# A change to a kernel

A Trainium2 kernel in raw Bass. Each change is traced through the code before it is run; then its result is given, and at the end why.

## The inputs

From the reference program:

~~~python
kernel_name = 'mk_gnn_resnorm_d4_gnn_r8_1d0580'
~~~

The reference program's inputs, by name, type and shape:

~~~text
x: float32 [6250, 64]
src: int32 [206250]
dst: int32 [206250]
edge_attr_16: float32 [206250, 16]
edge_attr_32: float32 [206250, 32]
L0_gnn_W1: float32 [160, 64]
L0_gnn_b1: float32 [64]
L0_gnn_W2: float32 [64, 64]
L0_gnn_b2: float32 [64]
L1_gnn_W_l: float32 [64, 64]
L1_gnn_b_l: float32 [64]
L1_gnn_W_r: float32 [64, 64]
L1_gnn_b_r: float32 [64]
L1_gnn_W_e: float32 [16, 64]
L1_gnn_att: float32 [4, 16]
L1_gnn_bias: float32 [64]
L1_gnn_gamma: float32 [64]
L1_gnn_beta: float32 [64]
L2_gnn_W: float32 [64, 64]
L2_gnn_a: float32 [128]
~~~

## The kernel

This version passes the check below. Parts that the changes do not touch are left out, as marked.

~~~python
import numpy as np
import concourse.bass as bass
from concourse import mybir
from contextlib import ExitStack
F32 = mybir.dt.float32
BF16 = mybir.dt.bfloat16
I32 = mybir.dt.int32
ALU = mybir.AluOpType
ACT = mybir.ActivationFunctionType
AX = mybir.AxisListType.X
P = 128
N = 6250
# ... lines 13 to 15 left out
B = 7
Q = 4
# ... lines 18 to 77 left out
class Batch:
# ... lines 79 to 89 left out
    def exists(self):
        return not isinstance(self.n, int) or 0 <= self.n < NB
    def used(self, back=0):
        return self.n + 1 - back
    def landed(self, dmas=1):
        return (self.turn + 1) * (16 * dmas)
# ... lines 96 to 102 left out
        return self.turn * (16 * dmas)
def wait(eng, sem, count):
    if not isinstance(count, int) or count > 0:
        eng.wait_ge(sem, count)
def over_batches(first, step):
    for n in range(first, NB + 3):
        step(Batch(0, n))
def bc(ap, axis, shape):
    return ap.unsqueeze(axis).to_broadcast(shape)
def load_windows(nc, eng, L, S, win, win_in, b, tiles):
    _, bases = nc.values_load_multi_w_load_instructions(
        S["base_row"][0:1, bass.ds(b.n * B + tiles[0], len(tiles))], engines=[eng.engine], min_val=0, max_val=N,
        skip_runtime_bounds_check_because="they are destinations, which lie in 0..N")
    for j, base in zip(tiles, bases):
        eng.dma_start(win[:, b.q, j, :], L.window_table[bass.ds(base, P), :]).then_inc(win_in[b.q], 16)
def state_of(S, M):
    return S["masks"][:, :, :, :].rearrange("p r a e -> p (r a e)")[0:M, 0:NTP]
def top_of(S, M):
    return S["masks"][:, :, :, :].rearrange("p r a e -> p (r a e)")[0:M, NTP:2 * NTP]
def tail_turns(groups, arrays):
    first = groups[0][0]
    return [(to, (rows, c), (n - first) * B, k, j0, min(512 // k, B - j0)) for to, rows in arrays
            for c, (n, k) in enumerate(groups) for j0 in range(0, B, 512 // k)]
def widen(v, L, wide, tails):
    k, c = wide.shape[0], D // L.heads
    tops = tails[:, :, L.msg:L.row]
    v.tensor_copy(wide[:, :, 0:D].rearrange("n b (h c) -> n b h c", c=c), bc(tops, 3, [k, B, L.heads, c]))
    return v.tensor_copy(wide[:, :, D:L.msg], tops)
def edge_pass(nc, L, S, hist):
    soft = L.heads > 0
    H = L.heads
    ax = L.attr
    sums_after = 2 if soft else 1
    groups = {0: [], 32: [(0, 4), (4, 3)], 16: [(0, 7)]}[ax]
    ctx = ExitStack()
    with ctx:
        def sb(name, shape, dt=F32):
            return ctx.enter_context(nc.sbuf_tensor(f"{L.name}_{name}", shape, dt))
        def pb(name, shape):
            return ctx.enter_context(nc.psum_tensor(f"{L.name}_{name}", shape, F32))
        def sem(name):
            return ctx.enter_context(nc.semaphore(f"{L.name}_{name}"))
        G = sb("G", [P, GQ, B * L.gathered])
        rel = sb("rel", [P, Q, B * P], BF16)
        same = sb("same", [P, Q, B, P])
        out_rows = sb("out_rows", [P, Q, B * L.row])
        Gv = G[:].rearrange("p q (b w) -> p q b w", b=B)
        outv = out_rows[:].rearrange("p q (b w) -> p q b w", b=B)
        relv = rel[:].rearrange("p q (b e) -> p q b e", b=B)
        sums = [pb(f"sums{n}", [P, 512]) for n in range(2)]
        in_psum = pb("in_psum", [P, 2 * 512])
        assert CONSTS % 2 == 0 and CONSTS // 2 <= 2 * 512 - D
        consts, att_of = in_psum[:, 0:CONSTS // 2].bitcast(BF16), in_psum[:, 2 * 512 - D:2 * 512]
        rel_of, lane_of, lanes_of = (consts[:, o:o + w] for o, w in ((0, NT), (LANES, 1), (LANES, D // 2)))
        steps2_of = consts[:, STEPS2:CONSTS].rearrange("p (e k) -> p e k", k=K2)
        if L.window:
            hot = sb("hot", [P, Q, B, P], L.win_dt)
            win = sb("win", [P, Q, B, L.parts * L.window], L.win_dt)
            z = [pb(f"z{n}", [P, 512]) for n in range(2)]
            zs = sb("zs", [P, Q, B * L.window])
            act_out = sb("act_out", [P, Q, B * L.window]) if soft else zs
        if ax:
            attrT = sb("attrT", [P, 2, FOUR, len(groups), P])
        if soft:
            logits = sb("logits", [P, Q, B * H]) if H > 1 else act_out
            edges = sb("edges", [B * H, Q, 2, P])
            segmax = sb("segmax", [B * H, Q, P])
            diff = sb("diff", [P, Q, B * H])
            msg = sb("msg", [P, Q, B, L.msg])
            mb_cols = B * H + B * H % 2
            max_at = B * L.window + B * L.window % 2
            turned_at = [zb[:, 512 - P:512] for zb in z] if max_at + mb_cols + B * H <= 512 - P else [pb("turned_ps", [P, P])] * 2
            lt_in = [bank[0:B * H, :] for bank in turned_at]
            max_in = [zb[:, max_at:max_at + mb_cols] for zb in z]
            weight_in = [zb[:, max_at + mb_cols:max_at + mb_cols + B * H] for zb in z]
        if hist:
            count_ps = pb("count_ps", [P, 512])
            one_bf, ones_row = sb("one_bf", [P, 1], BF16), sb("ones_row", [1, P], BF16)
            step_edges, step_node = sb("step_edges", [P, SB]), sb("step_node", [P, SB])
            step_hi, step_lo, whole = sb("step_hi", [P, SB]), sb("step_lo", [P, SB]), sb("whole", [P, SB], I32)
            step_in = sb("step_in", [SB, P])
            step_run = sb("step_run", [SB, P])
            step_last = sb("step_last", [SB, P])
            step_carry = sb("step_carry", [P, SB + 1])
            first_tile = sb("first_tile", [1, SB], I32)
            ranks = Rank(nc, ctx, S, count_ps)
            minus_steps = sb("minus_steps", [1, SB], BF16)
            minus_lanes = sb("minus_lanes", [1, P], BF16)
            tile_lane = sb("tile_lane", [P, PORTION])
            tile_of = S["work"][:, :, :].rearrange("p k f -> p (k f)")[:, 0:PORTION * P].rearrange("p (b e) -> p b e", e=P)
            scratch = S["masks"][:, :, :, :].rearrange("p r a e -> p (r a e)").bitcast(BF16)
            tile_hot, rho = (scratch[:, a * PORTION * P:(a + 1) * PORTION * P].rearrange("p (b e) -> p b e", e=P)
                             for a in range(2))
        build_from, build_end, per_batch, first_octet = BUILD[L.name]
        block_count = (build_end - build_from) * per_batch
        build_ps = pb("build_ps", [P, 512])
        banks = [build_ps, count_ps] if hist else [build_ps]
        build_of = [bank[:, 0:OCTET * HI].rearrange("p (h e) -> p h e", e=OCTET) for bank in banks]
        assert per_batch % len(banks) == 0
        if per_batch:
            ring = 2 * per_batch
            hots = sb("hots", [P, max(ring * OCTET * (P + HI), PORTION * ROW_W if hist else 0)], BF16)
            hot_src = hots[:, 0:ring * OCTET * P].rearrange("p (q g e k) -> p q g e k", q=ring, g=OCTET // K2, k=K2)
            hot_key = hots[:, ring * OCTET * P:ring * OCTET * (P + HI)].rearrange(
                "p (q g e k) -> p q g e k", q=ring, g=OCTET // K2, k=K2)
            area = hots[:, :].bitcast(F32)
        else:
            area = sb("area", [P, TA])
        if hist:
            node_lo, node_hi = (hots[:, o:o + 2 * OCTET * w].rearrange("p (q e w) -> p q e w", q=2, e=OCTET)
                                for o, w in ((0, P), (2 * OCTET * P, HI)))
            step_rows = hots[:, 0:PORTION * ROW_W].rearrange("p (b w) -> p b w", w=ROW_W)
        work, masks = (S[k] for k in ("work", "masks"))
        work = work[:, :, :].rearrange("p k f -> p (k f)")
        masks = masks[:, :, :, :].rearrange("p r a e -> p (r a e)")
        halves = [whole.bitcast(BF16)[:, 0:HALF_W].rearrange("p (h e) -> p h e", e=P) for whole in (masks, work)]
        M = L.msg
        tail_sums, tail_max = work[0:M, 0:TA], work[0:M, TA:2 * TA]
        state, top = state_of(S, M), top_of(S, M)
        fade, gate = masks[0:M, 0:TA], area[0:M, 0:TA]
        tails = masks[:, 0:2 * B * L.row].rearrange("p (c b w) -> p c b w", c=2, b=B)
        wide = masks[:, NTP:NTP + 2 * B * M].rearrange("p (c b w) -> p c b w", c=2, b=B)
        place = work if soft else masks[:, NTP:2 * NTP]
        carried_rows = place[:, 0:RA * L.row].rearrange("p (r w) -> p r w", r=RA)
        turns = tail_turns(PASS_TAILS, [(tail_sums, tails)] + ([(tail_max, wide)] if soft else []))
        rows_back = [(a, r) for a in ((state, top) if soft else (state,)) for r in range(RA)]
        backs = [rows_back[k:k + 512 // M] for k in range(0, len(rows_back), 512 // M)]
        turns_at = PASS_C + 1
        scan_at = turns_at + len(turns)
        backs_at = scan_at + (3 if soft else 1)
        gathered = [S[f"gathered{q}"] for q in range(GQ)]
        rel_in = [sem(f"rel_in{q}") for q in range(Q // 2)]
        stored = [sem(f"stored{q}") for q in range(Q)]
        placed, att_placed = sem("placed"), sem("att_placed")
        masks_made = sem("masks_made")
        written = sem("written")
        sums_made = sem("sums_made")
        sums_copied = sem("sums_copied")
        z_added = sem("z_added")
        act_done = sem("act_done")
        if L.window:
            win_in = [sem(f"win_in{q}") for q in range(Q)]
            hot_made = sem("hot_made")
# ... lines 246 to 275 left out
        lg_ready = (logits_ready if H > 1 else act_done) if soft else None
# ... lines 277 to 297 left out
        def _(sp):
            def load_rel(r):
                if r.exists() and r.c % 2 == 0:
                    wait(sp, masks_made, r.used(Q - 1))
# ... lines 302 to 304 left out
            def step(i):
# ... lines 306 to 308 left out
                if b.exists():
                    if L.window:
                        wait(sp, z_made, b.used(Q))
                        if ax and b.c % FOUR == 0:
                            wait(sp, z_made, b.used(FOUR + 1))
# ... lines 314 to 316 left out
                        load_windows(nc, sp, L, S, win, win_in, b, range(0, SP_TILES))
                o = i + (-1 - sums_after)
                if o.exists():
                    wait(sp, sums_copied, o.used())
# ... lines 321 to 323 left out
                if o.exists() and builds(o):
# ... lines 325 to 341 left out
                if soft and b.exists():
                    wait(sp, max_ready, b.used(Q))
# ... lines 344 to 352 left out
            def load_tails():
                end = PASS_TAILS[-1][0] + PASS_TAILS[-1][1]
                for n in range(end - Q, end):
                    sp.wait_ge(stored[n % Q], Batch(0, n).landed())
# ... lines 357 to 394 left out
            for n in range(NB - Q, NB):
                sp.wait_ge(stored[n % Q], Batch(0, n).landed())
# ... lines 397 to 402 left out
        def _(pool):
            for n in range(NB):
                b = Batch(0, n)
                wait(pool, z_made, b.used(1 if soft or n < GQ else GQ - 2))
# ... lines 407 to 420 left out
        def _(dve):
            def one_hots(b):
                wait(dve, rel_in[b.q // 2], b.landed())
                wait(dve, z_made, b.used(Q))
                if L.win_dt == BF16:
                    nc.vector.tensor_tensor(
                        hot[:, b.q, :, :].rearrange("p b (a e) -> p (b a) e", e=D // 2),
                        rel[:, b.q, :].rearrange("p (b e) -> p b e", e=D // 2), bc(lanes_of, 1, [P, 4 * B, D // 2]),
                        ALU.is_equal
                    ).then_inc(hot_made, 1)
                else:
                    nc.vector.tensor_tensor(hot[:, b.q, :, :], relv[:, b.q, :, :],
                                            bc(lane_of, 2, [P, B, P]), ALU.is_equal).then_inc(hot_made, 1)
            def same_destination(b):
                wait(dve, rel_in[b.q // 2], b.landed())
                wait(dve, sums_made, b.used(Q))
                nc.vector.tensor_tensor(same[:, b.q, :, :], relv[:, b.q, :, :],
                                        bc(rel_of[:, bass.ds(b.n * B, B)], 2, [P, B, P]),
                                        ALU.is_equal).then_inc(masks_made, 1)
            def add_gathered(b):
                wait(dve, gathered[b.gq], b.rows_landed(L.index))
                wait(dve, z_made, b.used())
                if H == 1:
                    wait(dve, logits_turned, b.used(1))
                if not soft:
                    wait(dve, sums_made, b.used(Q))
# ... lines 447 to 449 left out
                nc.vector.tensor_tensor(total.rearrange("p (b w) -> p b w", w=w),
                                        made.rearrange("p (b w) -> p b w", w=w),
                                        Gv[:, b.gq, :, L.gathered - w:L.gathered], ALU.add).then_inc(z_added, 1)
            def leaky(b):
                wait(dve, below_made, b.used())
                nc.vector.scalar_tensor_tensor(out=act_out[:, b.q, :], in0=zs[:, b.q, :], scalar=1.0 - SLOPE,
                                               in1=z[b.q % 2][:, 0:B * L.window], op0=ALU.mult, op1=ALU.add
                                               ).then_inc(act_done, 1)
            def prefix(b):
                wait(dve, logits_turned, b.used())
                wait(dve, edges_in[b.q], b.landed())
# ... lines 461 to 463 left out
                wait(dve, prefix_done, b.used())
                wait(dve, max_turned, b.used(Q))
                nc.vector.tensor_tensor_scan(segmax[:, b.q, ::-1], edges[:, b.q, 1, ::-1], lt_ps[:, ::-1],
                                             0.0, ALU.add, ALU.max).then_inc(max_ready, 1)
            def heads_dot(b):
                wait(dve, act_done, b.used())
                g4 = act_out[:, b.q, :].rearrange("p (b w) -> p b w", b=B)
                nc.vector.tensor_tensor(zs[:, b.q, :].rearrange("p (b w) -> p b w", b=B), g4,
                                        bc(att_of, 1, [P, B, D]), ALU.mult).then_inc(att_done, 1)
                wait(dve, att_done, b.used())
# ... lines 474 to 476 left out
            def subtract_max(b):
                wait(dve, max_turned, b.used())
                wait(dve, weights_ready, b.used(Q))
# ... lines 480 to 482 left out
            def weigh(b):
                wait(dve, weights_ready, b.used())
                c = D // H
                nc.vector.tensor_tensor(
                    msg[:, b.q, :, 0:D].rearrange("p b (h c) -> p b h c", c=c),
                    Gv[:, b.gq, :, 0:D].rearrange("p b (h c) -> p b h c", c=c),
                    bc(weight_in[(b.q + 1) % 2].rearrange("p (b h) -> p b h", h=H), 3, [P, B, H, c]), ALU.mult
# ... lines 490 to 513 left out
            def step(i):
                if not soft and (i + 1).exists():
                    one_hots(i + 1)
                p, d = i + (-1), i + (-2)
                if soft and d.exists():
                    subtract_max(d)
                if i.exists():
                    add_gathered(i)
                if soft:
                    if d.exists():
                        weigh(d)
                    if i.exists():
                        leaky(i)
                    if p.exists():
                        prefix(p)
                    if i.exists() and H > 1:
                        heads_dot(i)
                if i.exists():
# ... lines 532 to 535 left out
                if i.exists() and builds(i):
                    for k in range(per_batch):
                        build_hots(i, k)
                if soft and (i + 2).exists():
# ... lines 540 to 574 left out
            def build_hots(b, k):
# ... lines 576 to 579 left out
                for hot_of, of_step, w in ((hot_src, S["src_lo"], P), (hot_key, S["keys"], HI)):
                    last = nc.vector.tensor_tensor(
                        hot_of[:, slot(b, k), :, :, :], bc(steps2_of[:, 0:w, :], 1, [P, OCTET // K2, w, K2]),
                        bc(of_step[:, cols].rearrange("p (g k) -> p g k", k=K2), 2, [P, OCTET // K2, w, K2]), ALU.is_equal)
                last.then_inc(hots_made, 1)
            chain = Chain(dve, chain_s) if hist else None
            def step_work(n):
# ... lines 587 to 605 left out
                for h, (k, m) in enumerate(PORTIONS):
                    if n == HOT_AT[h]:
# ... lines 608 to 614 left out
                        v.tensor_tensor(tile_hot[:, 0:m, :], tile_of[:, 0:m, :], bc(tile_lane[:, 0:m], 2, [P, m, P]),
# ... lines 616 to 637 left out
        def _(act):
            def copy_sums(b):
                wait(act, sums_made, b.used())
                wait(act, stored[b.q], b.landed_before())
                act.activation(outv[:, b.q, :, 0:L.msg],
                               sums[b.q % 2][:, 0:B * L.msg].rearrange("p (b w) -> p b w", b=B), ACT.Copy
                               ).then_inc(sums_copied, 1)
            def nonlinear(b):
                wait(act, z_added, b.used())
                if soft:
                    wait(act, logits_ready if H > 1 else act_done, b.used(Q))
                    act.activation(zs[:, b.q, :], z[b.q % 2][:, 0:B * L.window], ACT.Relu, scale=-1.0
                                   ).then_inc(below_made, 1)
                else:
                    wait(act, sums_made, b.used(Q))
                    act.activation(act_out[:, b.q, :], zs[:, b.q, :], ACT.Relu).then_inc(act_done, 1)
            def exponentiate(b):
                wait(act, diff_ready, b.used())
                wait(act, sums_made, b.used(Q))
# ... lines 657 to 664 left out
                at, loops = half_of(b, k)
                h, e = at // HALF_OCTETS, at % HALF_OCTETS * OCTET
                if e == 0:
                    if hist and isinstance(b.n, int):
                        wait(act, edges_summed, len(PORTIONS))
                    if h >= 2:
                        wait(act, blocks_out[h % 2], (loops // 2 + h // 2) * 16)
                act.activation(halves[h % 2][:, :, e:e + OCTET], build_of[at % len(banks)], ACT.Copy).then_inc(blocks_copied, 1)
            def copy_tails(n):
                if 0 <= n - turns_at < len(turns):
                    to, _, t0, k, j0, m = turns[n - turns_at]
                    act.wait_ge(turned, n - turns_at + 1)
                    if n == turns_at and per_batch:
                        act.wait_ge(blocks_out[1], halves_stored(1))
                    act.activation(to[:, t0:t0 + k * B].rearrange("f (n b) -> f b n", b=B)[:, j0:j0 + m, :],
                                   build_ps[0:M, 0:m * k].rearrange("f (b n) -> f b n", b=m), ACT.Copy
                                   ).then_inc(turns_copied, 1)
                if soft and n == scan_at + 1:
                    act.wait_ge(tops_shifted, 1)
                    act.activation(tail_max, tail_max, ACT.Exp)
                    act.activation(fade[:, 1:TA], fade[:, 1:TA], ACT.Exp).then_inc(faded, 1)
                if 0 <= n - backs_at < len(backs):
                    some = backs[n - backs_at]
                    act.wait_ge(back, n - backs_at + 1)
                    for a in (state, top):
                        at = [k for k, (b, _) in enumerate(some) if b is a]
                        if at:
                            part, to = (slice(0, M), slice(0, M)) if a is state else (slice(D, M), slice(M, L.row))
                            k, m, r = at[0], len(at), some[at[0]][1]
                            last = act.activation(
                                carried_rows[:, r:r + m, to],
                                build_ps[:, k * M:(k + m) * M].rearrange("p (r f) -> p r f", r=m)[:, :, part], ACT.Copy)
                    last.then_inc(back_copied, 1)
            def copy_cols(n):
                for h, q, g in step_groups(n):
                    act.wait_ge(groups_made, q + 1)
                    for to, a in ((S["src_lo"][:, q * P:(q + 1) * P], 0), (S["keys"][:, q * P:(q + 1) * P], 1),
                                  (rho[:, g, :], 2)):
                        if h and a == 2:
                            act.wait_ge(tiles_hot, h + 1)
                        act.activation(to, group_cols(q)[:, a * P:(a + 1) * P], ACT.Copy).then_inc(cols_copied, 1)
            def step(i):
                w = i + 2
                if L.window and w.exists():
                    wait(act, z_made, w.used(Q))
                    load_windows(nc, act, L, S, win, win_in, w, range(SP_TILES, B))
                p, d = i + (-1), i + (-2)
                if not soft and d.exists() and builds(d):
                    copy_octet(d, per_batch - 1)
                if soft and d.exists():
                    exponentiate(d)
                if L.window and i.exists():
                    nonlinear(i)
                if soft and d.exists() and builds(d):
                    copy_octet(d, per_batch - 1)
                if p.exists() and builds(p):
                    copy_octet(p, 0)
                if isinstance(i.n, int) and i.n - 1 >= turns_at:
                    copy_tails(i.n - 1)
                old = i + (-1 - sums_after)
                if old.exists():
                    copy_sums(old)
                if p.exists() and builds(p):
                    for k in range(1, per_batch - 1):
                        copy_octet(p, k)
                if hist and isinstance(i.n, int):
                    copy_cols(i.n)
            over_batches(-2, step)
# ... lines 733 to 744 stand in the diff
                for t0, nt in groups or [(0, B)]:
                    if ax:
                        g = groups.index((t0, nt))
                        pe.matmul(z[b.q % 2][:, t0 * w:(t0 + nt) * w], attrT[0:nt * ax, b.four, b.c % FOUR, g, :],
                                  S["attr_w"][ax][0:nt * ax, 0:nt * w], start=True, stop=True)
                    for j in range(t0, t0 + nt):
                        for part in range(L.parts):
                            last = pe.matmul(z[b.q % 2][:, j * w:(j + 1) * w], hot[:, b.q, j, :],
                                             win[:, b.q, j, part * w:(part + 1) * w],
                                             start=not ax and part == 0, stop=True, skip_group_check=True)
                last.then_inc(z_made, 1)
            def turn_max(b):
                wait(pe, max_ready, b.used())
                if isinstance(b.n, int):
                    wait(pe, act_done, min(b.n + 2, NB))
                else:
                    wait(pe, act_done, b.used(-1))
                pe.matmul(max_in[(b.q + 1) % 2], segmax[:, b.q, :], ident[0:B * H, 0:mb_cols], start=True, stop=True
                          ).then_inc(max_turned, 1)
            def turn_logits(b):
                wait(pe, lg_ready, b.used())
                wait(pe, max_ready, b.used(1))
# ... lines 767 to 772 stand in the diff
                elif L.window:
# ... lines 774 to 780 stand in the diff
                    elif L.window:
                        rhs = act_out[:, b.q, j * D:(j + 1) * D]
                    else:
                        rhs = Gv[:, b.gq, j, :]
                    last = pe.matmul(sums[b.q % 2][:, j * L.msg:(j + 1) * L.msg], same[:, b.q, j, :], rhs,
                                     start=True, stop=True)
                last.then_inc(sums_made, 1)
            def sum_edges(n):
                for h, (k, m) in enumerate(PORTIONS):
                    if n == KEYS_AT[h] + 1:
                        pe.wait_ge(keys_made, h + 1)
                        wait(pe, cols_copied, 3 * (k + m))
                        for g in range(m):
                            last = pe.matmul(count_ps[:, k + g:k + g + 1], tile_hot[:, g, :], one_bf[:, :], start=True, stop=True)
                        last.then_inc(edges_summed, 1)
            def count_nodes(n):
                g = n - COUNT_AT - 1
                if 0 <= g < len(COUNT_GROUPS):
                    if g == 0:
                        wait(pe, blocks_copied, block_count)
                    pe.wait_ge(nodes_hot, g + 1)
                    m = COUNT_GROUPS[g][1]
                    for e in range(m):
                        last = pe.matmul(count_ps[0:HI, 0:P], node_hi[:, g % 2, e, :], node_lo[:, g % 2, e, :],
                                         start=g == 0 and e == 0, stop=g == len(COUNT_GROUPS) - 1 and e == m - 1,
                                         skip_group_check=True)
                    last.then_inc(nodes_counted, 1)
                if n == RANK_AT[0]:
                    ranks.sum_rows(pe)
                if n == RANK_AT[2]:
                    ranks.turn(pe)
            def build_octet(b, k):
                if hist and isinstance(b.n, int) and b.n == build_from and k == 0:
                    pe.wait_ge(cols_copied, 3 * SB)
                wait(pe, hots_made, octet(b, k + 1))
                wait(pe, blocks_copied, octet(b, k + 1 - len(banks)))
                if hist and isinstance(b.n, int) and b.n == build_from and k == 1:
                    pe.wait_ge(edges_read, 1)
                to = build_of[half_of(b, k)[0] % len(banks)]
                for e in range(OCTET):
                    g, j = e // K2, e % K2
                    last = pe.matmul(to[:, :, e], hot_src[:, slot(b, k), g, :, j], hot_key[:, slot(b, k), g, :, j],
                                     start=True, stop=True)
                last.then_inc(blocks_made, 1)
            def turn_steps(n):
                if n == 4:
                    pe.wait_ge(step_scanned, 1)
                    pe.transpose(build_ps[:, 0:SB], step_run[:, :], ident[0:SB, 0:SB])
                    pe.matmul(build_ps[:, D:D + SB], step_last[:, :], ident[0:SB, 0:SB], start=True, stop=True
                              ).then_inc(step_turned, 1)
                for h, q, g in step_groups(n):
                    k, m = PORTIONS[h]
                    pe.wait_ge(rows_in, 16 * (k + m))
                    pe.wait_ge(tiles_hot, h + 1)
                    wait(pe, cols_copied, 3 * (q - 1))
                    hot_tiles, to = tile_hot[:, g, :], group_cols(q)
                    pe.matmul(to[:, 0:P], step_rows[:, g, 0:P], hot_tiles, start=True, stop=True)
                    pe.matmul(to[:, P:2 * P], step_rows[:, g, P:2 * P], hot_tiles, start=True, stop=True)
                    pe.matmul(to[:, 2 * P:3 * P], step_rows[:, g, 2 * P:3 * P], hot_tiles, start=True, stop=False)
                    pe.matmul(to[:, 2 * P:3 * P], step_rows[:, g, 3 * P:4 * P], hot_tiles, start=False, stop=False)
                    pe.matmul(to[:, 2 * P:3 * P], ones_row[:, :], minus_lanes[:, :], start=False, stop=False)
                    pe.matmul(to[:, 2 * P:3 * P], ones_row[:, :],
                              minus_steps[:, q:q + 1].to_broadcast([1, P]), start=False, stop=True
                              ).then_inc(groups_made, 1)
            def step(i):
                p = i + (-1)
                if not soft and p.exists() and builds(p):
                    build_octet(p, 0)
                if L.window and (i + 1).exists():
                    make_z(i + 1)
                if p.exists() and builds(p) and per_batch == 4:
                    build_octet(p, 1)
                if soft and p.exists():
                    turn_max(p)
# ... lines 855 to 860 stand in the diff
                if p.exists() and builds(p) and per_batch == 4:
                    build_octet(p, 2)
                if hist and isinstance(i.n, int):
                    if i.n < start:
                        turn_steps(i.n)
                        sum_edges(i.n)
                    count_nodes(i.n)
                if p.exists() and builds(p):
                    build_octet(p, per_batch - 1)
                if isinstance(i.n, int) and i.n >= turns_at:
                    turn_tails(i.n)
            def turn_tails(n):
                if 0 <= n - turns_at < len(turns):
                    _, (rows_in_sbuf, c), _, k, j0, m = turns[n - turns_at]
                    if n == turns_at:
                        pe.wait_ge(tails_in, 16 * len(PASS_TAILS))
                        wait(pe, blocks_copied, block_count)
                    if rows_in_sbuf is wide:
                        pe.wait_ge(wide_made, 1)
                    wait(pe, turns_copied, n - turns_at)
                    for j in range(m):
                        last = pe.transpose(build_ps[0:M, j * k:(j + 1) * k], rows_in_sbuf[0:k, c, j0 + j, 0:M],
                                            ident[0:k, 0:k])
                    last.then_inc(turned, 1)
                if 0 <= n - backs_at < len(backs):
                    pe.wait_ge(scanned, 1)
                    pe.wait_ge(turns_copied, len(turns))
                    wait(pe, back_copied, n - backs_at)
                    for j, (a, r) in enumerate(backs[n - backs_at]):
                        last = pe.transpose(build_ps[:, j * M:(j + 1) * M], a[:, r * P:(r + 1) * P], ident[0:M, 0:M])
                    last.then_inc(back, 1)
            for r in range(RB):
                m = min(P, LANES - r * P)
                pe.transpose(consts[:, r * P:r * P + m], S["rel_bf"][0:m, r, :], S["ident_bf"][0:m, 0:m])
            for k in range(K2):
                o = STEPS2 + k * P
                pe.transpose(consts[:, o:o + P], S["lanes2"][:, k, :], S["ident_bf"][:, :])
            pe.transpose(consts[:, LANES:STEPS2], S["iota"][0:D // 2, :], S["ident_bf"][0:D // 2, 0:D // 2]
                         ).then_inc(placed, 1)
            over_batches(-1, step)
class Chain:
    def __init__(self, eng, sem):
        self.eng, self.sem, self.count = eng, sem, 0
    def __call__(self, instruction):
        instruction.then_inc(self.sem, 1)
        self.count += 1
        self.eng.wait_ge(self.sem, self.count)
def prepare(nc, L, S, A):
    ctx = ExitStack()
    with ctx:
        def sb(name, shape, dt=F32):
            return ctx.enter_context(nc.sbuf_tensor("prep_" + name, shape, dt))
        def sem(name):
            return ctx.enter_context(nc.semaphore("prep_" + name))
        rows = {k: sb(k + "_rows", [P, RB, P], I32) for k in ("src", "dst")}
        f = {k: sb(k + "_f", [P, RB, P]) for k in ("src", "dst", "rel", "hi", "lo")}
        hi_int = sb("hi_int", [P, RB, P], I32)
        rel_bf = S["rel_bf"]
        masks = S["masks"]
        borders = sb("borders", [RB, 2, P], I32)
        next_first = sb("next_first", [RB, P], I32)
        last_before = sb("last_before", [RB, P], I32)
        ends = sb("ends", [RB, P])
        starts = sb("starts", [RB, P])
        one_int = sb("one_int", [1, 2], I32)
        last_a = sb("last_a", [D + HEADS, NT], I32)
        last_b = sb("last_b", [D + HEADS, NT], I32)
        iota_i = sb("iota_i", [P, P], I32)
        lane_i, lane2_i, lane2 = sb("lane_i", [P, 1], I32), sb("lane2_i", [P, 1], I32), sb("lane2", [P, 2])
        tile_rows = S["src_lo"][:, 0:RB * ROW_W].rearrange("p (r w) -> p r w", w=ROW_W)
        tile_no, tile_at = sb("tile_no", [P, RB], I32), sb("tile_at", [P, RB], I32)
        tile_f, pair_f, tile_lo = sb("tile_f", [P, RB]), sb("pair_f", [P, RB]), sb("tile_lo", [P, RB])
        step_i = sb("step_i", [P, SB], I32)
        turned = [ctx.enter_context(nc.psum_tensor(f"prep_turned{n}", [P, SG * P], F32)) for n in range(2)]
        cleared = sem("cleared")
        numbered, tiles_placed, tile_rows_made = sem("numbered"), sem("tiles_placed"), sem("tile_rows_made")
        steps_cleared = sem("steps_cleared")
        chain_v = sem("chain_v")
        chain_g = sem("chain_g")
        edges_in = sem("edges_in")
# ... lines 941 to 1066 left out
        def _(dve):
# ... lines 1068 to 1084 left out
            v.tensor_copy(S["ident_bf"][:, :], S["ident"][:, :])
# ... lines 1086 to 1089 left out
            v.tensor_copy(S["lanes2"][:, :, :], bc(lane2[:, :], 2, [P, 2, P]))
# ... lines 1091 to 1107 left out
            v.scalar_tensor_tensor(out=tile_rows[:, :, 2 * P:3 * P], in0=f["hi"][:, :, :], scalar=float(P),
                                   in1=bc(pair_f[:, :], 2, [P, RB, P]), op0=ALU.mult, op1=ALU.add)
            v.tensor_tensor(tile_rows[:, :, 3 * P:4 * P], f["lo"][:, :, :], bc(tile_lo[:, :], 2, [P, RB, P]), ALU.add)
# ... lines 1111 to 1134 left out
            v.tensor_tensor(S["through"][:, :], last_a[:, :], last_b[:, :], ALU.is_equal)
# ... lines 1136 to 1182 left out
class Rank:
    def __init__(self, nc, ctx, S, ps):
        def sb(name, shape, dt=F32):
            return ctx.enter_context(nc.sbuf_tensor("rank_" + name, shape, dt))
        def sem(name):
            return ctx.enter_context(nc.semaphore("rank_" + name))
        self.nc, self.S = nc, S
        self.ones, self.upto, self.before = sb("ones", [HI, P]), sb("upto", [HI, P]), sb("before", [HI, 1])
# ... lines 1191 to 1195 left out
        v, S = self.nc.vector, self.S
# ... lines 1197 to 1205 left out
        v, S = self.nc.vector, self.S
# ... lines 1207 to 1216 left out
        v, S = self.nc.vector, self.S
# ... lines 1218 to 1230 left out
        ps, S, upto = self.ps, self.S, self.upto
# ... lines 1232 to 1236 left out
        self.nc, self.S, self.jobs = nc, S, jobs
# ... lines 1238 to 1283 left out
class Tables:
    def __init__(self, nc, ctx, L, S, projection):
        self.nc, self.L, self.S, self.projection = nc, L, S, projection
# ... lines 1287 to 1295 left out
    def on_vector(self, dve, c):
        v, L, q = self.nc.vector, self.L, c % 2
        k0, m0 = CHUNKS[c]
        def evacuate(k, m, product):
# ... lines 1300 to 1302 left out
            return v.tensor_tensor(out, product, bc(L.bias, 1, [P, m, L.cols]), ALU.add)
# ... lines 1304 to 1347 left out
        self.nc, self.L, self.S, self.projection = nc, L, S, projection
# ... lines 1349 to 1354 left out
        H = scored_nodes(self.S)
# ... lines 1356 to 1377 left out
def spread(ap, w):
    return bc(ap, 2, [ap.shape[0], ap.shape[1], w])
# ... lines 1380 to 1385 left out
def dense(nc, L, S, nxt):
    soft = L.heads > 0
    H, M, K = L.heads, L.msg, KN
    T, C = S["T_" + L.name], S["C_" + L.name]
    ctx = ExitStack()
    with ctx:
        def sb(name, shape, dt=F32):
            return ctx.enter_context(nc.sbuf_tensor(f"{L.name}_d_{name}", shape, dt))
        def sem(name):
            return ctx.enter_context(nc.semaphore(f"{L.name}_d_{name}"))
        node_sums = sb("node_sums", [P, K * L.row])
        sums = node_sums[:, :].rearrange("p (k w) -> p k w", k=K)
# ... lines 1398 to 1402 left out
        through = S["through"][0:M, TA:NT]
# ... lines 1404 to 1522 left out
        def _(pe):
# ... lines 1524 to 1539 left out
            if L.name == "gatv2":
                for src, ps_all, ready, done in ((nodes[:, :, :], bn_ps[0], rows_ready, sum_made),
                                                 (sums[:, :, 0:D], bn_ps[1], bn_squared, squares_made)):
# ... lines 1543 to 1562 left out
        def _(act):
# ... lines 1564 to 1573 left out
            for n, (src, m) in enumerate(backs):
                act.wait_ge(back, n + 1)
                part, to = (slice(0, M), slice(0, M)) if src is state else (slice(D, M), slice(M, L.row))
                act.activation(rows[:, 0:m, to], ps[n % 2][:, 0:m * P].rearrange("p (r f) -> p r f", r=m)[:, :, part],
# ... lines 1578 to 1582 left out
            if L.name == "gatv2":
                for g in range(len(GROUPS)):
                    weights_of(g)
                for c in range(NCH):
                    act.wait_ge(bn_centred, c + 1)
                    act.activation(sums[:, span(c), 0:D], nodes[:, span(c), :], ACT.Square).then_inc(bn_squared, 1)
# ... lines 1589 to 1618 left out
        def _(dve):
# ... lines 1620 to 1641 left out
            def softmax_sums(g):
# ... lines 1643 to 1646 left out
                last_tile, carried, up = sums[:, s, :], into[:, s, :], node_top[:, s, :]
# ... lines 1648 to 1661 left out
                chain(v.tensor_tensor(weight[:, :, s, :], weight[:, :, s, :], bc(up, 1, [P, 2, n, H]), ALU.mult))
                for i, t in enumerate((last_tile, carried)):
                    last = v.tensor_tensor(t[:, :, 0:D].rearrange("p k (h c) -> p k h c", c=w),
                                           t[:, :, 0:D].rearrange("p k (h c) -> p k h c", c=w),
                                           bc(weight[:, i, s, :], 3, [P, n, H, w]), ALU.mult)
                chain(last)
                return v.tensor_tensor(nodes[:, s, :], last_tile[:, :, 0:D], carried[:, :, 0:D], ALU.add)
            def batch_norm():
                for g, (first, end) in enumerate(GROUPS):
# ... lines 1671 to 1673 left out
                    v.tensor_tensor(nodes[:, s, :], nodes[:, s, :], bc(S["bias"][:, :], 1, [P, n, D]), ALU.add
# ... lines 1675 to 1678 left out
                for c in range(NCH):
                    s = span(c)
                    v.tensor_tensor(nodes[:, s, :], nodes[:, s, :], bc(mean[:, :], 1, [P, s.stop - s.start, D]),
# ... lines 1682 to 1689 left out
                for c in range(NCH):
                    s = span(c)
                    chain(v.tensor_tensor(nodes[:, s, :], nodes[:, s, :],
                                          bc(scale[:, :], 1, [P, s.stop - s.start, D]), ALU.mult))
                    v.tensor_tensor(nodes[:, s, :], nodes[:, s, :], shifted_x[:, s, :], ALU.add).then_inc(gelu_in, 1)
            def combine(c):
# ... lines 1696 to 1702 left out
                if L.name == "mlp":
                    v.tensor_tensor(nodes[:, s, :], sums[:, s, :], into[:, s, :], ALU.add).then_inc(summed, 1)
                elif L.name == "gat":
# ... lines 1706 to 1709 left out
                    chain(v.scalar_tensor_tensor(out=sums[:, s, 0:D], in0=nodes[:, s, :], scalar=0.0,
                                                 in1=X[:, s, :], op0=ALU.max, op1=ALU.add))
                    dve.wait_ge(elu_out, c + 1)
                    chain(v.scalar_tensor_tensor(out=nodes[:, s, :], in0=neg[:, s, :], scalar=-1.0,
                                                 in1=sums[:, s, 0:D], op0=ALU.add, op1=ALU.add))
            def add_projected(c):
# ... lines 1716 to 1718 left out
                chain(v.tensor_tensor(own, spread(S["degree"][:, s], D), bc(S["b2"][:, :], 1, [P, m, D]), ALU.mult))
# ... lines 1720 to 1752 left out
            if L.name == "gatv2":
                chain(v.tensor_tensor(shifted_x[:, :, :], X[:, 0:K, :], bc(S["beta"][:, :], 1, [P, K, D]), ALU.add))
# ... lines 1755 to 1784 left out
        before = m * len(DVE_UNITS) + sum(w < u for w in DVE_UNITS)
# ... lines 1786 to 1790 left out
def soft_layer(nc, L, S, nxt):
    J, CE, SW = len(SOFT_SPANS), CHUNKS_EACH, SPAN_HALVES * P
    ctx = ExitStack()
    with ctx:
        def sb(name, shape, dt=F32):
            return ctx.enter_context(nc.sbuf_tensor(f"gsoft_{name}", shape, dt))
        def pb(name):
            return ctx.enter_context(nc.psum_tensor(f"gsoft_{name}", [P, 512], F32))
        def sem(name):
            return ctx.enter_context(nc.semaphore(f"gsoft_{name}"))
        X, nodes, H = S["X"], S["work"], scored_nodes(S)
# ... lines 1802 to 1814 left out
        tiles, before, gates = S["tiles_by_half"], sb("before", [SB, P]), sb("gates_made", [SB, P])
# ... lines 1816 to 1826 left out
        turned_ps, above = pb("turned_ps"), pb("above")
        open_weight = [pb(f"open_weight{q}") for q in range(2)]
        score_ps = turned_ps
        counted = [pb(f"counted{q}") for q in range(2)]
        acc = [pb(f"acc{q}") for q in range(2)]
# ... lines 1832 to 1912 left out
        def _(pool):
            def fetch(c, landed):
                pool.indirect_dma_start(
                    out=scores[:, c:c + 1], out_offset=None, in_=L.window_table,
                    in_offset=bass.IndirectOffsetOnAxis(ap=node[:, c:c + 1], axis=0)).then_inc(landed, 16)
# ... lines 1918 to 1924 left out
            def find_rise(j):
                w, to, r = width(j), fade[:, j % 2, :], bent
                pool.wait_ge(rise_ready, j + 1)
                nc.gpsimd.tensor_tensor(to[:, 1:w], r[:, 1:w], r[:, 0:w - 1], ALU.subtract).then_inc(rise_made, 1)
            def gate_rise(j):
                w, to = width(j), fade[:, j % 2, :]
                pool.wait_ge(rise_made, j + 1)
                nc.gpsimd.tensor_tensor(to[:, 0:w], to[:, 0:w], gate[:, j % 2, 0:w], ALU.add).then_inc(fade_ready, 1)
# ... lines 1933 to 1971 left out
        def _(pe):
# ... lines 1973 to 2002 left out
            def turn_merged(j):
# ... lines 2004 to 2006 left out
                for q in range(SOFT_SPANS[j][1]):
                    last = pe.matmul(turned_ps[:, q * W:(q + 1) * W], joined[:, q * P:(q + 1) * P], features[:, :],
# ... lines 2009 to 2012 left out
            for a in range(2):
                last = pe.matmul(turned_ps[:, a * P:a * P + SB], tiles[:, a * P:(a + 1) * P], ident[0:SB, 0:SB],
# ... lines 2015 to 2036 left out
        def _(act):
# ... lines 2038 to 2055 left out
            for n, m, u in units(0, TIMES):
# ... lines 2057 to 2063 left out
                if (n - LAG - CE - 2) % CE == 0 and u == 0 and 0 <= j < J:
# ... lines 2065 to 2067 left out
                    act.activation(rows[:, j % 2, 0:q * W], turned_ps[:, 0:q * W], ACT.Copy).then_inc(rows_copied, 1)
# ... lines 2069 to 2080 left out
        def _(dve):
            v = nc.vector
            chain = Chain(dve, chain_v)
            def prepare_nodes():
                def mark(chunk):
                    h = chunk * UNITS
                    v.tensor_tensor(exceeds[:, h:h + UNITS, :], bc(place[:, h:h + UNITS], 2, [P, UNITS, P]),
                                    bc(levels[:, :], 1, [P, UNITS, P]), ALU.is_gt).then_inc(grid_made, 1)
# ... lines 2089 to 2100 left out
                chain(v.tensor_tensor(node_f[:, :], start_of[:, :], turned_ps[:, 0:SB], ALU.subtract))
# ... lines 2102 to 2107 left out
                chain(v.tensor_copy(home_f[:, :], turned_ps[:, P:P + SB]))
                chain(v.tensor_tensor(home_f[:, :], home_f[:, :], turned_ps[:, 0:SB], ALU.subtract))
# ... lines 2110 to 2119 left out
                chain(v.tensor_scalar(minus_last[:, :, :], bc(S["ident"][0:D, 0:D], 1, [D, 2, D]), ends[0:D, 0:1], None,
# ... lines 2121 to 2174 left out
            def find_fade(j):
                w, to, r = width(j), fade[:, j % 2, :], bent
                if j == 0:
                    v.memset(to[:, 0:1], 0.0)
                else:
                    chain(v.tensor_tensor(to[:, 0:1], r[:, 0:1], last_r[:, 0:1], ALU.subtract))
# ... lines 2181 to 2251 left out
assert sum(m for _, m in PARTS_OF) == KN
# ... lines 2253 to 2263 left out
def mean_layer(nc, L, S, out):
    H = SB
    ctx = ExitStack()
    with ctx:
        def sb(name, shape, dt=F32):
            return ctx.enter_context(nc.sbuf_tensor(f"{L.name}_{name}", shape, dt))
        def sem(name):
            return ctx.enter_context(nc.semaphore(f"{L.name}_{name}"))
# ... lines 2272 to 2293 left out
        turned_ps = ctx.enter_context(nc.psum_tensor(f"{L.name}_turned_ps", [P, 512], F32))
# ... lines 2295 to 2343 left out
        def _(pe):
# ... lines 2345 to 2354 left out
            for a in range(2):
                last = pe.matmul(turned_ps[:, a * P:a * P + H], tiles[:, a * P:(a + 1) * P], S["ident"][0:H, 0:H],
# ... lines 2357 to 2398 left out
        def _(dve):
# ... lines 2400 to 2416 left out
            chain(v.tensor_scalar(off[:, :], turned_ps[:, 0:H], lane[:, 0:1], None, ALU.subtract))
            chain(v.tensor_tensor(node_f[:, :], start_of[:, :], off[:, :], ALU.subtract))
            v.tensor_copy(node[:, :], node_f[:, :]).then_inc(placed, 1)
            chain(v.tensor_copy(home_f[:, :], turned_ps[:, P:P + H]))
            chain(v.tensor_tensor(home_f[:, :], home_f[:, :], turned_ps[:, 0:H], ALU.subtract))
# ... lines 2422 to 2485 left out
def build(nc, A, out):
    def dram(name, shape, dt=F32):
        return nc.dram_tensor(name, shape, dt, kind="Internal").ap()
# ... lines 2489 to 2495 left out
    with ctx:
        def sb(name, shape, dt=F32):
            return ctx.enter_context(nc.sbuf_tensor(name, shape, dt))
        row = D + 2 * HEADS
        S = {
# ... lines 2501 to 2504 left out
            "ident": sb("ident", [P, P]), "ident_bf": sb("ident_bf", [P, P], BF16),
            "tri": sb("tri", [HI, HI]), "ones": sb("ones", [P, P]), "counts": sb("counts", [HI, P]),
            "through": sb("through", [D + HEADS, NT]), "carry_row": sb("carry_row", [P, RB], I32),
# ... lines 2508 to 2547 left out
def feature_rows(attr, groups, tiles):
    width = attr.shape[1]
# ... lines 2550 to 2556 left out
def kernel(**inputs):
# ... lines 2558 to 2561 left out
    for name in INPUTS:
        a = np.ascontiguousarray(inputs[name])
        arrays["in_" + name] = a
        A[name] = nc.dram_tensor("in_" + name, a.shape, mybir.dt.from_np(a.dtype), kind="ExternalInput").ap()
    for name, rows in (("attr_rows_32", feature_rows(np.asarray(inputs["edge_attr_32"]), 2, 4)),
                       ("attr_rows_16", feature_rows(np.asarray(inputs["edge_attr_16"]), 1, B))):
        arrays["in_" + name] = rows
        A[name] = nc.dram_tensor("in_" + name, rows.shape, F32, kind="ExternalInput").ap()
# ... lines 2570 to 2573 left out
~~~

## The check

Each version is built for the chip and then run in the instruction-level simulator with its race detector on. The run must end, and the outputs must be finite and agree with the reference within bounds. A version can fail by a data race, a semaphore race, a deadlock, NaN or inf, wrong values, a read of memory that it has not written, or a refusal by the build. The simulator fills memory that was never written with NaN and refuses most reads of bytes that still belong to an earlier tile.

## Change 1, to the kernel above

~~~diff
--- before.py
+++ after.py
@@ -733,12 +733,17 @@
         @block.tensor
         def _(pe):
             ident = S["ident"]
+            def keep_busy(to, n):
+                for _ in range(n):
+                    pe.matmul(to.rearrange("p (g e) -> p g e", e=P), S["ident_bf"][:, :],
+                              bc(S["ident_bf"][:, :], 1, [P, 512 // P, P]), start=True, stop=True)
             def make_z(b):
-                wait(pe, hot_made, b.used())
-                wait(pe, win_in[b.q], b.landed(B))
                 wait(pe, act_done if soft else z_added, b.used(2))
                 if soft:
                     wait(pe, msg_ready, b.used(3))
+                keep_busy(z[b.q % 2][:, :], 3 if soft else 5)
+                wait(pe, hot_made, b.used())
+                wait(pe, win_in[b.q], b.landed(B))
                 w = L.window
                 if ax:
                     wait(pe, attr_in[b.four], b.fours_landed())
@@ -767,6 +772,8 @@
                 wait(pe, msg_ready, b.used(2))
                 pe.transpose(lt_in[(b.q + 1) % 2], logits[:, b.q, :], ident[:, :]).then_inc(logits_turned, 1)
             def make_sums(b):
+                wait(pe, sums_copied, b.used(2))
+                keep_busy(sums[b.q % 2][:, :], 3 if soft else 5)
                 wait(pe, masks_made, b.used())
                 if soft:
                     wait(pe, msg_ready, b.used())
@@ -774,7 +781,6 @@
                     wait(pe, act_done, b.used())
                 else:
                     wait(pe, gathered[b.gq], b.rows_landed(L.index))
-                wait(pe, sums_copied, b.used(2))
                 for j in range(B):
                     if soft:
                         rhs = msg[:, b.q, j, :]
@@ -855,6 +861,10 @@
                     if builds(p):
                         build_octet(p, 0)
                 if soft and i.exists():
+                    s = i + (-sums_after)
+                    if s.exists():
+                        wait(pe, sums_copied, s.used(2))
+                        keep_busy(sums[s.q % 2][:, :], 4)
                     turn_logits(i)
                 if (i + (-sums_after)).exists():
                     make_sums(i + (-sums_after))
~~~

### Trace

1. Hunks in diff order.
 - (a) New `keep_busy(to, n)`: n bf16 matmuls of `S["ident_bf"]`, 512 fp32 columns into one whole PSUM bank. In `make_z`, the waits on `hot_made` and `win_in` move behind the waits on `act_done`/`z_added` and `msg_ready`, with 3 or 5 fillers into `z[b.q % 2]` between.
 - (b) `make_sums`: the `sums_copied` wait comes first, then fillers into `sums[b.q % 2]`.
 - (c) The old place of that wait goes away.
 - (d) In the soft step, before `turn_logits(i)`: with s = i-2, a wait on `sums_copied` and 4 fillers into `sums[s.q % 2]`.

2. Is the filler legal? The stationary operand is [128,128] bf16. The moving one is `bc(..., 1, [P, 4, P])`, 512 elements with a zero step, read from SBUF. The output is [P,4,128] fp32, exactly 2 KiB. The Trainium skill limits a matmul to one bank and 512 moving columns, so it fits. Both operands are bf16 and PSUM is fp32.

3. Who writes `ident_bf` first? `v.tensor_copy(S["ident_bf"][:, :], S["ident"][:, :])` in `prepare`. The PE already reads it in `pe.transpose(consts..., S["ident_bf"])` ahead of `over_batches(-1, step)`, so the first filler, `make_z(0)` at step -1, meets written bytes.

4. What lives in a whole z bank in a soft layer? z(b) in bank b%2; `lt_in`, `max_in` and `weight_in` of batch b in bank (b+1)%2, unless the logits have their own `turned_ps`. The filler now overwrites these too. At step i `make_z(i+1)` hits bank (i+1)%2, which may hold z(i-1) and the logits, maximum and weights of i-2.

5. Does anyone still need those? `act_done` with used(2) = i covers `leaky(i-1)`, the last reader of z(i-1). It follows `add_gathered` and, through `below_made`, the Relu. `msg_ready` with used(3) = i-1 covers `weigh(i-2)`. That waits `weights_ready`, behind `diff_ready`, `max_turned` and `max_ready`, so `prefix(i-2)` and `subtract_max(i-2)` have read their parts. The exact increment of `msg_ready` is in left-out lines.

6. By hand.
 - `make_z(1)`: counts 0 and -1, no waits, bank 1 not yet used.
 - `make_z(2)`: `act_done` >= 1, bank 0 holds only z(0).
 - `make_z(3)`: `act_done` >= 2, `msg_ready` >= 1, so z(1) and weights(0) in bank 1 are spent.
 - `make_z(50)`: `act_done` >= 49, `msg_ready` >= 48; z(48) and weights(47) are spent.
 - The last, `make_z(NB-1)`, has the same distances.

 `turn_max(i-1)` goes to bank i%2, `turn_logits(i)` to `turned_ps` after the filler. Nothing live is lost.

7. Did the moved `hot_made` wait keep the banks apart? At the filler, possible other-engine work in the z banks is `add_gathered(i)`, `nonlinear(i)` and `leaky(i)`, all in bank i%2. The filler is in the other bank. `hot` and `win` are not read by it, and their waits still stand before the real matmuls.

8. Non-soft z: `z_added` with used(2) covers `add_gathered(b-2)`, the reader of z; `nonlinear` then reads `zs` in SBUF. Closed.

9. Could fillers spoil accumulation? They set the written bits over the bank. The first real matmul of each z group has start=True (the `ax` matmul, or part 0), which clears and overwrites; later parts add only to columns just written. With two attribute groups, the second start comes after the first group ends. Sums use start=True for each j. Filler values never survive in columns that get read.

10. Sums banks: `make_sums(b)` waits `sums_copied` >= b-1, thus `copy_sums(b-2)`, the bank's last reader. For hunk (d), s = i-2 gives count i-3. i=2: s=0, count -1, no wait. i=4: s=2, count 1, and `copy_sums(0)` has freed bank 0. i=50: s=48, count 47, copies up to 46. `sums_made(s)` is not yet raised, so ACT is not in that bank.

11. Can the earlier wait close a cycle? `copy_sums(i-4)` is in ACT step i-1. It needs `sums_made(i-4)` from PE step i-2, and work before it needs at most `build_octet(i-2, 0)` from PE step i-1 and `max_turned(i-3)`, also earlier. `turn_logits(i)` is not among them. Moreover `make_z(i+1)`, where it exists, waited for `weigh(i-2)`, which needs `exponentiate(i-2)`, issued by ACT after that copy. In `make_z` and `make_sums` the waits are the same set, reordered, with no PE increment between. No cycle.

12. Weighing: only the PE gains work, and no semaphore gains an increment. The riskiest access is the whole-bank filler over `max_in` and `weight_in`; `wait(pe, msg_ready, b.used(3))`, placed before it, closes it. For sums it is `wait(pe, sums_copied, s.used(2))`. The forecast is a pass, with slight doubt from left-out lines.

Verdict before the run: it passes the check (chance of passing: 92 in 100).

### Result

The version passed the check. It also gave the right result on a Trainium2 chip.

## Why change 1 passed

A near version failed with a data race:

~~~text
PsumBankConflict: PSUM bank conflict (core 0): DVE READ(gatv2_turned_ps) and the earlier PE WRITE(gatv2_turned_ps) both use PSUM bank 6, partitions 0-31, and nothing orders them: the earlier instruction is PE instruction #15047 and engine DVE is only synchronized with PE instructions through #15042.
Prior Instruction I-74841 :  PE Matmult out=[dt.float32@gatv2_turned_ps_set+128:[[512, 128], [1, 384]]] in=[dt.bfloat16@ident_bf_set:[[128, 128], [0, 3], [1, 128]], dt.bfloat16@ident_bf_set:[[128, 128], [1, 128]]] start_tensor_calc=True stop_tensor_calc=True tile_size=(128, 128) tile_position=(0, 0) 
[cut]
~~~

From that version to this one (the hunks that bear on the fault; one other is left out):

~~~diff
--- before.py
+++ after.py
@@ -172,6 +172,5 @@
             mb_cols = B * H + B * H % 2
             max_at = B * L.window + B * L.window % 2
-            turned_ps = pb("turned_ps", [P, 512])
-            turned_at, spare_ps = [turned_ps[:, 0:P]] * 2, turned_ps[:, P:512]
+            turned_at = [zb[:, 512 - P:512] for zb in z] if max_at + mb_cols + B * H <= 512 - P else [pb("turned_ps", [P, P])] * 2
             lt_in = [bank[0:B * H, :] for bank in turned_at]
             max_in = [zb[:, max_at:max_at + mb_cols] for zb in z]
@@ -736,16 +735,14 @@
             ident = S["ident"]
             def keep_busy(to, n):
-                w = to.shape[1]
                 for _ in range(n):
                     pe.matmul(to.rearrange("p (g e) -> p g e", e=P), S["ident_bf"][:, :],
-                              bc(S["ident_bf"][:, :], 1, [P, w // P, P]), start=True, stop=True)
+                              bc(S["ident_bf"][:, :], 1, [P, 512 // P, P]), start=True, stop=True)
             def make_z(b):
                 wait(pe, act_done if soft else z_added, b.used(2))
-                if not soft:
-                    keep_busy(z[b.q % 2][:, :], 5)
+                if soft:
+                    wait(pe, msg_ready, b.used(3))
+                keep_busy(z[b.q % 2][:, :], 3 if soft else 5)
                 wait(pe, hot_made, b.used())
                 wait(pe, win_in[b.q], b.landed(B))
-                if soft:
-                    wait(pe, msg_ready, b.used(3))
                 w = L.window
                 if ax:
@@ -866,9 +862,10 @@
                         build_octet(p, 0)
                 if soft and i.exists():
-                    keep_busy(spare_ps, 5)
+                    s = i + (-sums_after)
+                    if s.exists():
+                        wait(pe, sums_copied, s.used(2))
+                        keep_busy(sums[s.q % 2][:, :], 4)
                     turn_logits(i)
                 if (i + (-sums_after)).exists():
-                    if soft:
-                        keep_busy(spare_ps, 5)
                     make_sums(i + (-sums_after))
                 if p.exists() and builds(p) and per_batch == 4:
@@ -881,6 +878,4 @@
                 if p.exists() and builds(p):
                     build_octet(p, per_batch - 1)
-                if soft:
-                    keep_busy(spare_ps, 5)
                 if isinstance(i.n, int) and i.n >= turns_at:
                     turn_tails(i.n)
~~~

The fillers carry no useful data, so the risk is where they land and when. The Trainium skill's PSUM page says two engines on one bank and quadrant collide even at disjoint columns, so a whole bank must be drained first.

In a soft layer the tightest place is `keep_busy(z[b.q % 2][:, :], 3 if soft else 5)`. For b = i+1 that bank may hold z(i-1) and the logits, maximum and weights of i-2. `wait(pe, act_done if soft else z_added, b.used(2))` asks for i and covers `leaky(i-1)`. `wait(pe, msg_ready, b.used(3))` asks for i-1 and, through `weigh(i-2)`, covers the rest. The sums fillers stand behind `sums_copied` with `used(2)`.

The near version put fillers in `spare_ps`, columns 128 to 511 of the bank whose first 128 columns hold the turned logits. The call after `turn_logits(i)` had no wait in between. The message shows this: PE #15047 writes 384 columns at +128 in bank 6, while DVE is synchronized only through #15042. #15047 is the fifth PE instruction after #15042, which fits a call of five fillers, so #15042 is likely the transpose and the read likely `prefix`. This version drops `spare_ps`. No filler touches `turned_ps` if it exists; otherwise the logits sit in z, behind the `msg_ready` wait.

The rule comes from that skill page and the message.

The trace in hindsight. The forecast was right. Steps 4 and 5 decided it, with step 10 for the sums banks: they took the filler as a write to the whole bank and traced the readers they named to waits before it. The recounts hold: `make_z(50)` waits for 49 and 48, and the sums filler at i = 50 waits for 47, covering copies up to 46. Step 5 rested on the left-out increment of `msg_ready`; the run's pass supports its reading. Step 11's finding that there is no cycle is borne out by the run ending. The chip's correct result was reported separately for this version; the near version on a chip is not run.

To carry over. When dummy matmuls are added to keep the PE busy, check for each call that every other engine's access to the target PSUM bank is ordered with it, either finished before it or waiting for it, even where the columns are disjoint.
